# First block: bias vectors loaded as rows and transposed on TensorE, and the query gather/spread through DRAM regrouped into fewer, wider DMAs with the mask rows sent ahead

A Trainium2 kernel in raw Bass, reviewed for correctness before it was run.

## The reference

~~~python
import numpy as np
import jax
import jax.numpy as jnp
def _softmax(x, axis=-1):
    return jax.nn.softmax(x, axis=axis)
def _gelu(x):
    return jax.nn.gelu(x, approximate=True)
def _silu(x):
    return jax.nn.silu(x)
def _sigmoid(x):
    return jax.nn.sigmoid(x)
def _layernorm(x, axis=-1, eps=1e-05):
    m = jnp.mean(x, axis=axis, keepdims=True)
    v = jnp.var(x, axis=axis, keepdims=True)
    return (x - m) / jnp.sqrt(v + eps)
def _scatter_add(tgt, idx, src, axis=0):
    return tgt.at[idx].add(src)
def _segment_sum(src, seg, n):
    return jax.ops.segment_sum(src, seg, n)
kernel_name = 'mk_cond_resid_d2_seqx_r8_5bebac'
def setup_inputs(seed: int=0):
    np.random.seed(seed)
    _w = jnp.asarray
    def _rec_inputs():
        import jax
        import jax.numpy as jnp
        _rk = jax.random.key(seed)
        x = 7.22e-05 + 1 * jax.random.normal(jax.random.fold_in(_rk, 1), (16, 128, 256), jnp.float32)
        _lenS = 128 - jax.random.randint(jax.random.fold_in(_rk, 7), (16,), 0, max(1, 128 // 4) + 1, jnp.int32)
        _lenS2 = 128 - jax.random.randint(jax.random.fold_in(_rk, 8), (16,), 0, max(1, 128 // 4) + 1, jnp.int32)
        cond_2048 = jax.random.bernoulli(jax.random.fold_in(_rk, 11), 0.5063, (16, 256)).astype(jnp.float32)
        return (x, cond_2048)
    x, cond_2048 = _rec_inputs()
    def _L0_cond_setup():
        import jax, jax.numpy as jnp
        import numpy as np
        NH = 8
        NEG = -1e+30
        key = jax.random.key(seed)
        k1, k2, k3, k4 = jax.random.split(key, 4)
        B, D, T = (4, 128, 256)
        x = jax.random.normal(k1, (B, D, T), dtype=jnp.float32)
        mask = jax.random.randint(k2, (B, T), 0, 2).astype(jnp.float32)
        lim = float(np.sqrt(6.0 / (D + D)))
        Wq = jax.random.uniform(k3, (D, D), dtype=jnp.float32, minval=-lim, maxval=lim)
        Wo = jax.random.uniform(k4, (D, D), dtype=jnp.float32, minval=-lim, maxval=lim)
        return {'x': x, 'mask': mask, 'Wq': Wq, 'Wo': Wo}
    _L0_cond_all = _L0_cond_setup()
    _L0_cond_in = {k: v for k, v in _L0_cond_all.items() if k in ('Wq', 'Wo')}
    del _L0_cond_all
    def _L1_cond_setup():
        import jax, jax.numpy as jnp
        import numpy as np
        DIM = 256
        H = 16
        DH = 128
        INNER = H * DH
        MLP = 4 * DIM
        B, T = (2, 256)
        EPS = 1e-06
        def _ln(x):
            mu = jnp.mean(x, axis=-1, keepdims=True)
            var = jnp.var(x, axis=-1, keepdims=True)
            return (x - mu) * jax.lax.rsqrt(var + EPS)
        key = jax.random.key(seed)
        ks = jax.random.split(key, 12)
        s = 0.02
        return {'x': jax.random.normal(ks[0], (B, T, DIM), jnp.float32), 'timestep_embed': jax.random.normal(ks[1], (B, DIM), jnp.float32), 'ada_w': jax.random.normal(ks[2], (DIM, 6 * DIM), jnp.float32) * s, 'ada_b': jnp.zeros((6 * DIM,), jnp.float32), 'qkv_w': jax.random.normal(ks[3], (DIM, 3 * INNER), jnp.float32) * s, 'qkv_b': jnp.zeros((3 * INNER,), jnp.float32), 'out_w': jax.random.normal(ks[4], (INNER, DIM), jnp.float32) * s, 'out_b': jnp.zeros((DIM,), jnp.float32), 'ffn_w1': jax.random.normal(ks[5], (DIM, MLP), jnp.float32) * s, 'ffn_b1': jnp.zeros((MLP,), jnp.float32), 'ffn_w2': jax.random.normal(ks[6], (MLP, DIM), jnp.float32) * s, 'ffn_b2': jnp.zeros((DIM,), jnp.float32)}
    _L1_cond_all = _L1_cond_setup()
    _L1_cond_in = {k: v for k, v in _L1_cond_all.items() if k in ('ada_w', 'ada_b', 'qkv_w', 'qkv_b', 'out_w', 'out_b', 'ffn_w1', 'ffn_b1', 'ffn_w2', 'ffn_b2')}
    del _L1_cond_all
    return {'x': x, 'cond_2048': cond_2048, 'L0_cond_Wq': _L0_cond_in['Wq'], 'L0_cond_Wo': _L0_cond_in['Wo'], 'L1_cond_ada_w': _L1_cond_in['ada_w'], 'L1_cond_ada_b': _L1_cond_in['ada_b'], 'L1_cond_qkv_w': _L1_cond_in['qkv_w'], 'L1_cond_qkv_b': _L1_cond_in['qkv_b'], 'L1_cond_out_w': _L1_cond_in['out_w'], 'L1_cond_out_b': _L1_cond_in['out_b'], 'L1_cond_ffn_w1': _L1_cond_in['ffn_w1'], 'L1_cond_ffn_b1': _L1_cond_in['ffn_b1'], 'L1_cond_ffn_w2': _L1_cond_in['ffn_w2'], 'L1_cond_ffn_b2': _L1_cond_in['ffn_b2']}
def reference(x, cond_2048, L0_cond_Wq, L0_cond_Wo, L1_cond_ada_w, L1_cond_ada_b, L1_cond_qkv_w, L1_cond_qkv_b, L1_cond_out_w, L1_cond_out_b, L1_cond_ffn_w1, L1_cond_ffn_b1, L1_cond_ffn_w2, L1_cond_ffn_b2):
    import jax
    import jax.numpy as jnp
    def _L0_cond_ref(x, mask, Wq, Wo):
        import jax, jax.numpy as jnp
        import numpy as np
        NH = 8
        NEG = -1e+30
        B, D, T = x.shape
        dk = D // NH
        scale = 1.0 / jnp.sqrt(jnp.asarray(dk, x.dtype))
        xt = jnp.transpose(x, (0, 2, 1))
        q = xt @ Wq.T
        qh = q.reshape(B, T, NH, dk).transpose(0, 2, 1, 3)
        scores = scale * jnp.einsum('bhqd,bhkd->bhqk', qh, qh)
        cmask = mask[:, None, None, :]
        rmask = mask[:, None, :, None]
        logits = (scores * cmask + (1.0 - cmask) * NEG) * rmask
        attn = jax.nn.softmax(logits, axis=-1)
        ctx = jnp.einsum('bhqk,bhkd->bhqd', attn, qh)
        ctx = ctx.transpose(0, 2, 1, 3).reshape(B, T, D)
        out = ctx @ Wo.T
        return jnp.transpose(out, (0, 2, 1))
    def _L1_cond_ref(x, timestep_embed, ada_w, ada_b, qkv_w, qkv_b, out_w, out_b, ffn_w1, ffn_b1, ffn_w2, ffn_b2):
        import jax, jax.numpy as jnp
        import numpy as np
        DIM = 256
        H = 16
        DH = 128
        INNER = H * DH
        MLP = 4 * DIM
        B, T = (2, 256)
        EPS = 1e-06
        def _ln(x):
            mu = jnp.mean(x, axis=-1, keepdims=True)
            var = jnp.var(x, axis=-1, keepdims=True)
            return (x - mu) * jax.lax.rsqrt(var + EPS)
        Bc, Tc, D = x.shape
        ada = (timestep_embed @ ada_w + ada_b)[:, None, :]
        shift1, scale1, gate1, shift2, scale2, gate2 = jnp.split(ada, 6, axis=-1)
        x1 = _ln(x) * (1.0 + scale1) + shift1
        qkv = (x1 @ qkv_w + qkv_b).reshape(Bc, Tc, 3, H, DH)
        q, k, v = (qkv[:, :, 0], qkv[:, :, 1], qkv[:, :, 2])
        scale = DH ** (-0.5)
        attn = jnp.einsum('bthd,bshd->bhts', q, k) * scale
        attn = jax.nn.softmax(attn, axis=-1)
        attn_out = jnp.einsum('bhts,bshd->bthd', attn, v).reshape(Bc, Tc, INNER)
        attn_out = attn_out @ out_w + out_b
        x = x + gate1 * attn_out
        x2 = _ln(x) * (1.0 + scale2) + shift2
        h = jax.nn.gelu(x2 @ ffn_w1 + ffn_b1, approximate=False)
        x = x + gate2 * (h @ ffn_w2 + ffn_b2)
        return x
    x = x + _L0_cond_ref(x, cond_2048, L0_cond_Wq, L0_cond_Wo)
    x = x + _L1_cond_ref(x, cond_2048, L1_cond_ada_w, L1_cond_ada_b, L1_cond_qkv_w, L1_cond_qkv_b, L1_cond_out_w, L1_cond_out_b, L1_cond_ffn_w1, L1_cond_ffn_b1, L1_cond_ffn_w2, L1_cond_ffn_b2)
    return x
_drawn_inputs = setup_inputs
def setup_inputs(seed=0):
    import zlib
    import numpy as np
    out = dict(_drawn_inputs(seed))
    spreads = {'L1_cond_ada_b': (0.0, 0.765),
     'L1_cond_qkv_b': (0.0, 0.709),
     'L1_cond_out_b': (0.0, 0.709),
     'L1_cond_ffn_b1': (0.0, 0.8),
     'L1_cond_ffn_b2': (0.0, 0.68)}
    factors = {'L1_cond_qkv_w': 6.023,
     'L1_cond_out_w': 3.813,
     'L1_cond_ffn_w1': 4.302,
     'L1_cond_ffn_w2': 3.969}
    for name, (base, spread) in spreads.items():
        noise = np.random.default_rng([zlib.crc32(name.encode()), seed]).standard_normal(out[name].shape)
        drawn = base * np.exp(spread * noise) if base else spread * noise
        out[name] = jnp.asarray(drawn.astype(out[name].dtype))
    for name, factor in factors.items():
        out[name] = (out[name] * factor).astype(out[name].dtype)
    return out
~~~

## The kernel before

This version passed the check below.

Parts that the change does not touch are left out, as marked.

~~~python
from contextlib import ExitStack
import concourse.bass as bass
from concourse import mybir
ALU = mybir.AluOpType
ACT = mybir.ActivationFunctionType
F32 = mybir.dt.float32
F32R = mybir.dt.float32r
I32 = mybir.dt.int32
AX_X = mybir.AxisListType.X
P = 128
B, T, DIM = 16, 128, 256
NH, DK = 8, 16
UNITS = B // 2 * 4
NEG = -1e30
H, DH = 16, 128
KT = DIM // P
INNER = H * DH
MLP = 4 * DIM
MC = MLP // P
GB = 4
NG = B // GB
GT = GB * T
HP = 32
ROWS_ONE = 48
EPS = 1e-6
QKV_COLS = KT * 3 * INNER
CHUNK = 1024
SC = DH ** -0.5
FFN_BLOCKS = [i * INNER for i in range(4)]
X2_COL = 4 * INNER
LINKS = 12
C_AQ, C_AK, C_BH, C_RA, C_RB, C_CA, C_CB, C_ID = 0, 1, 2, 3, 4, 5, 6, 8
def wait(eng, sem, value):
    if not isinstance(value, int) or value > 0:
        eng.wait_ge(sem, value)
def build(nc, x, cond, Wq, Wo, ada_w, ada_b, qkv_w, qkv_b, out_w, out_b, ffn_w1, ffn_b1, ffn_w2, ffn_b2, consts, out):
    top = ExitStack()
    def sem(name):
        return top.enter_context(nc.semaphore(name))
    def sb(ctx, name, shape, dt=F32):
        return ctx.enter_context(nc.sbuf_tensor(name, shape, dt))
    with top:
        X = sb(top, "X", [P, B, DIM])
        w_hi = sb(top, "w_hi", [P, QKV_COLS], F32R)
        w_lo = sb(top, "w_lo", [P, QKV_COLS], F32R)
        cst = sb(top, "cst", [P, C_ID + P])
        ada = sb(top, "ada", [P, 12, B])
        gb1 = sb(top, "gb1", [P, KT, B])
        gb2 = sb(top, "gb2", [P, KT, B])
        qkvb = sb(top, "qkvb", [P, 3, H])
        qb_s = sb(top, "qb_s", [P, H])
        adab = sb(top, "adab", [P, 12])
        ob = sb(top, "ob", [P, KT])
        b1 = sb(top, "b1", [P, MC])
        b2 = sb(top, "b2", [P, KT])
        ident = cst[:, C_ID:C_ID + P]
        psum = [top.enter_context(nc.psum_tensor(f"bank{i}", [P, 512], F32)) for i in range(2)]
        psum.append(top.enter_context(nc.psum_tensor("pair", [P, 2, 512], F32)))
        ring = top.enter_context(nc.psum_tensor("ring", [P, 4, 512], F32))
        banks = psum[0:2] + [psum[2][:, i, :] for i in range(2)] + [ring[:, i, :] for i in range(4)]
        norm1 = Norm(sem, sb, top, "one")
        dve_n1, pe_n1 = sem("dve_n1"), sem("pe_n1")
        first_block(nc, sem, sb, x, cond, Wq, Wo, ada_w, ada_b, qkv_w, qkv_b, out_b, ffn_b1, ffn_b2,
                    consts, X, w_hi, w_lo, cst, ada, gb1, gb2, qkvb, qb_s, adab, ob, b1, b2, ident, psum, ring,
                    norm1, dve_n1, pe_n1)
        kept = nc.dram_tensor("kept", (B, T, DIM), F32).ap()
        saved, act_x2, dve_x2, pe_f1 = (sem(n) for n in ("saved", "act_x2", "dve_x2", "pe_f1"))
        norm2 = Norm(sem, sb, top, "two")
        x2f = sb(top, "x2f", [P, KT, B * T])
        wo_hi = sb(top, "wo_hi", [P, H * DIM], F32R)
        wo_lo = sb(top, "wo_lo", [P, H * DIM], F32R)
        attention(nc, sem, sb, kept, saved, norm1, dve_n1, pe_n1, norm2, X, w_hi, w_lo, wo_hi, wo_lo, ada, gb1, qkvb,
                  qb_s, ident, banks, out_w, ffn_w1, ffn_w2, x2f, act_x2, dve_x2, pe_f1)
        ffn(nc, sem, sb, kept, norm2, x2f, act_x2, dve_x2, pe_f1, X, w_hi, w_lo, wo_hi, wo_lo, ada, gb2, b1, ident,
            banks, out)
class Norm:
    def __init__(self, sem, sb, ctx, tag):
        self.sums = sb(ctx, f"sums_{tag}", [P, GB])
        self.mean = sb(ctx, f"mean_{tag}", [P, GB])
        self.squares = sb(ctx, f"squares_{tag}", [P, GB])
        self.var = sb(ctx, f"var_{tag}", [P, GB])
        self.half = sb(ctx, f"half_{tag}", [P, GB])
# ... lines 83 to 86 left out
        self.linked = sem(f"linked_{tag}")
def transposed(nc, ident, xn, half, bank):
    for k in range(KT):
        for b in range(2):
            last = nc.tensor.transpose(bank[:, (2 * k + b) * P:(2 * k + b + 1) * P],
                                       xn(2 * half + b)[:, k * P:(k + 1) * P], ident)
    return last
def row_sums(nc, norm, X, g, junk):
# ... lines 95 to 101 left out
def row_squares(nc, act, norm, X, g, junk):
    wait(act, norm.linked, g * LINKS + 1)
    nc.scalar.copy(norm.taken[:, :], norm.mean[:, 0:1])
    for b in range(GB):
        last = nc.scalar.activation(junk(b), X[:, bass.ds(g * GB + b, 1), :].rearrange("p o d -> p (o d)"), ACT.Square,
                                    bias=norm.mean[:, b:b + 1], accum_out=norm.squares[:, b:b + 1])
    last.then_inc(norm.act_squares, 1)
def deviations(dve, norm, g):
# ... lines 110 to 112 left out
    dve.tensor_scalar(norm.half[:, :], norm.var[:, :], -0.5, None, ALU.mult)
    dve.tensor_scalar(norm.rst[:, :].bitcast(I32), norm.var[:, :].bitcast(I32), -0.5, 1597463007.0,
                      ALU.mult, ALU.add).then_inc(norm.linked, 1)
    wait(dve, norm.linked, g * LINKS + 3)
    for i in range(3):
        dve.tensor_tensor(norm.work[:, :], norm.rst[:, :], norm.rst[:, :], ALU.mult).then_inc(norm.linked, 1)
        wait(dve, norm.linked, g * LINKS + 4 + 3 * i)
        dve.tensor_tensor(norm.work[:, :], norm.work[:, :], norm.half[:, :], ALU.mult).then_inc(norm.linked, 1)
        wait(dve, norm.linked, g * LINKS + 5 + 3 * i)
        dve.scalar_tensor_tensor(norm.rst[:, :], norm.work[:, :], 1.5, norm.rst[:, :], ALU.add,
                                 ALU.mult).then_inc(norm.linked, 1)
        wait(dve, norm.linked, g * LINKS + 6 + 3 * i)
def normal_rows(dve, norm, xn, X, g):
    for b in range(GB):
        last = dve.tensor_scalar(xn(b), X[:, bass.ds(g * GB + b, 1), :].rearrange("p o d -> p (o d)"),
                                 norm.mean[:, b:b + 1], norm.rst[:, b:b + 1], ALU.add, ALU.mult)
    return last
def first_block(nc, sem, sb, x, cond, Wq, Wo, ada_w, ada_b, qkv_w, qkv_b, out_b, ffn_b1, ffn_b2,
                consts, X, w_hi, w_lo, cst, ada, gb1, gb2, qkvb, qb_s, adab, ob, b1, b2, ident, psum, ring,
                norm1, dve_n1, pe_n1):
    NGR = UNITS // 4
    LAST = 4 * (NGR - 1) + 8
    LQ = 16 * 16
    vbank, tbank = psum[0], psum[1]
    O = psum[2]
    with ExitStack() as ctx:
        wT = sb(ctx, "wT", [P, 2, P])
        wq_h = sb(ctx, "wq_h", [P, P], F32R)
        wq_l = sb(ctx, "wq_l", [P, P], F32R)
        identr = sb(ctx, "identr", [P, P], F32R)
        cndT = sb(ctx, "cndT", [P, KT, B])
        mb = sb(ctx, "mb", [P, 2, 512])
        nb = sb(ctx, "nb", [1, 2, 512])
        xm = sb(ctx, "xm", [P, 512])
        xh = sb(ctx, "xh", [P, 512], F32R)
        xl = sb(ctx, "xl", [P, 512], F32R)
        qh = sb(ctx, "qh", [P, 512], F32R)
        ql = sb(ctx, "ql", [P, 512], F32R)
        QS = sb(ctx, "QS", [P, 2, 4, 512], F32R)
        KS = sb(ctx, "KS", [P, 2, 4, 512], F32R)
        mx = sb(ctx, "mx", [P, 4, 2], F32R)
        pt = sb(ctx, "pt", [P, 2, 2, 2, 512])
        V = sb(ctx, "V", [P, 2, 4, NH, HP])
        late = sb(ctx, "late", [P, 2048])
        rin = sb(ctx, "rin", [P, 2, 2 * NH])
        stage = sb(ctx, "stage", [P, 2, CHUNK])
        oT = late[:, 0:1024].rearrange("p (b n) -> p b n", b=2)
        ctxs = late[:, 1024:1536].rearrange("p (i n) -> p i n", i=4)
        ctxT = late[:, 1536:2048]
        first = pt[:, 0, :, :, :].rearrange("p a s n -> p (a s n)")
        wqo = first[:, 0:2 * P].rearrange("p (i n) -> p i n", i=2)
        cnd = first[0:B, 512:512 + DIM]
        aw = [late[:, 0:6 * DIM], pt[:, 1, :, :, :].rearrange("p a s n -> p (a s n)")[:, 0:6 * DIM]]
        l_cst, l_small, l_w, l_x0, l_x1, l_x, l_ada = (sem(n) for n in (
            "l_cst", "l_small", "l_w", "l_x0", "l_x1", "l_x", "l_ada"))
        l_mb = [sem("l_mb0"), sem("l_mb1")]
        l_q = [sem("l_q0"), sem("l_q1")]
        l_qd = [sem("l_qd0"), sem("l_qd1")]
        qd = nc.dram_tensor("qd", (2, 2, P, 512), F32).ap()
        l_st = [sem("l_st0"), sem("l_st1")]
        act_set, dve_set, set_done, pool_set, pe_wT, pe_ada, ada_done = (sem(n) for n in (
            "act_set", "dve_set", "set_done", "pool_set", "pe_wT", "pe_ada", "ada_done"))
        pool_m, pool_x, pe_q, act_q1, dve_ql, pe_v, act_v = (sem(n) for n in (
            "pool_m", "pool_x", "pe_q1", "act_q1", "dve_ql", "pe_v", "act_v"))
        pe_s, dve_max, pe_sh, act_exp, pe_pv = (sem(n) for n in ("pe_s", "dve_max", "pe_sh", "act_exp", "pe_pv"))
        act_o, pe_oT, dve_rin, dve_ctx, pe_ctxT, act_ctxT, pe_out, dve_x, act_hi, pool_lo = (sem(n) for n in (
            "act_o", "pe_oT", "dve_rin", "dve_ctx", "pe_ctxT", "act_ctxT", "pe_out", "dve_x", "act_hi", "pool_lo"))
        qkv_v = qkv_w.rearrange("(k p) n -> p k n", p=P)
        CHUNKS = QKV_COLS // CHUNK
        def normal(b):
            return mb[:, b // 2, b % 2 * DIM:(b % 2 + 1) * DIM]
        def tail_of(n, lag):
            g, r = divmod(n - lag, 4)
            return g if r == 0 and 0 <= g < NGR else None
        with nc.Block() as block:
            @block.sync
            def _(sp):
                def mask(g):
                    if g >= 2:
                        sp.wait_ge(pool_x, g - 1)
                        sp.wait_ge(l_q[g % 2], LQ * (g // 2))
                    src = cond[2 * g:2 * g + 2, :].rearrange("b d -> (b d)").partition_broadcast(P)
                    sp.dma_start(mb[:, g % 2, :], src).then_inc(l_mb[g % 2], 16)
                def gather(g):
                    sp.wait_ge(act_q1, g + 1)
                    sp.dma_start(qd[g % 2, 0], qh[:, :].bitcast(F32)).then_inc(l_qd[g % 2], 16)
                    sp.wait_ge(dve_ql, g + 1)
                    sp.dma_start(qd[g % 2, 1], ql[:, :].bitcast(F32)).then_inc(l_qd[g % 2], 16)
                def spread(g):
                    sp.wait_ge(l_qd[g % 2], 32 * (g // 2 + 1))
                    for dst, parts in ((QS, (0, 0, 1)), (KS, (0, 1, 0))):
                        for c, part in enumerate(parts):
                            v = qd[g % 2, part].rearrange("(j s d) n -> s d j n", s=2, d=DK)
                            for s in range(2):
                                r = 64 * s + DK * c
                                sp.dma_start(dst[r:r + DK, g % 2, :, :].bitcast(F32), v[s]).then_inc(l_q[g % 2], 16)
                    for dst, row in ((QS, mb), (KS, nb)):
                        for s in range(2):
                            r = 64 * s + ROWS_ONE
                            sp.dma_start(dst[r:r + 1, g % 2, :, :].bitcast(F32),
                                         row[0:1, g % 2, None, :].to_broadcast([1, 4, 512])).then_inc(l_q[g % 2], 16)
                def weights(c):
                    if c >= 2:
                        sp.wait_ge(pool_lo, 2 * (c - 1))
                    k, n = divmod(c, 3 * INNER // CHUNK)
                    sp.dma_start(stage[:, c % 2, :], qkv_v[:, k, n * CHUNK:(n + 1) * CHUNK]).then_inc(l_st[c % 2], 16)
                sp.dma_start(wqo[:, 0, :], Wq).then_inc(l_w, 16)
                sp.dma_start(cst[:, :], consts).then_inc(l_cst, 16)
                mask(0)
                sp.dma_start(X[:, 0:2, :], x[0:2].rearrange("b p d -> p b d")).then_inc(l_x0, 16)
                sp.dma_start(wqo[:, 1, :], Wo).then_inc(l_w, 16)
                sp.dma_start(cnd, cond).then_inc(l_w, 16)
                for k in range(KT):
                    sp.dma_start(aw[k], ada_w[k * P:(k + 1) * P, :]).then_inc(l_ada, 16)
                mask(1)
                sp.dma_start(X[:, 2:4, :], x[2:4].rearrange("b p d -> p b d")).then_inc(l_x1, 16)
                sp.dma_start(X[:, 4:B, :], x[4:B].rearrange("b p d -> p b d")).then_inc(l_x, 16)
                gather(0)
                spread(0)
                for dst, src, n in ((adab, ada_b, 12), (ob, out_b, KT), (b1, ffn_b1, MC), (b2, ffn_b2, KT)):
                    sp.dma_start(dst[:, :], src.rearrange("(n p) -> p n", p=P),
                                 allow_slow_non_contiguous=True).then_inc(l_small, 16)
                sp.dma_start(qkvb[:, :, :], qkv_b.rearrange("(s h p) -> p s h", s=3, p=P),
                             allow_slow_non_contiguous=True).then_inc(l_small, 16)
                weights(0)
                weights(1)
                for g in range(NGR - 1):
                    gather(g + 1)
                    if g + 2 < NGR:
                        mask(g + 2)
                    spread(g + 1)
                    for c in (2 * g + 2, 2 * g + 3):
                        if c < CHUNKS:
                            weights(c)
            @block.gpsimd
            def _(pool):
                def masked(g):
                    wait(pool, pool_x, g)
                    wait(pool, l_mb[g % 2], 16 * (g // 2 + 1))
                    pool.wait_ge((l_x0, l_x1, l_x)[min(g, 2)], 16)
                    pool.tensor_tensor(xm[:, :].rearrange("p (b d) -> p b d", b=2), X[:, 2 * g:2 * g + 2, :],
                                       mb[:, g % 2, :].rearrange("p (b d) -> p b d", b=2),
                                       ALU.mult).then_inc(pool_m, 1)
                    wait(pool, pool_m, 2 * g + 1)
                    wait(pool, pe_q, g)
                    pool.tensor_copy(xh[:, :], xm[:, :]).then_inc(pool_m, 1)
                    wait(pool, pool_m, 2 * g + 2)
                    pool.tensor_tensor(xl[:, :], xm[:, :], xh[:, :].bitcast(F32), ALU.subtract)
                    pool.tensor_scalar(nb[:, g % 2, :], mb[0:1, g % 2, :], -NEG * DK ** 0.5, NEG * DK ** 0.5,
                                       ALU.mult, ALU.add).then_inc(pool_x, 1)
                masked(0)
                pool.memset(V[:, :, :, :, DK + 1:HP], 0.0)
                pool.memset(V[:, :, :, :, DK:DK + 1], 1.0).then_inc(pool_set, 1)
                for n in range(UNITS):
                    if n % 4 == 0 and n // 4 + 1 < NGR:
                        masked(n // 4 + 1)
                    if n < 2 * CHUNKS:
                        wait(pool, act_hi, n + 1)
                        pool.tensor_tensor(w_lo[:, n * 512:(n + 1) * 512],
                                           stage[:, n // 2 % 2, n % 2 * 512:n % 2 * 512 + 512],
                                           w_hi[:, n * 512:(n + 1) * 512].bitcast(F32),
                                           ALU.subtract).then_inc(pool_lo, 1)
            @block.tensor
            def _(pe):
                def project(g):
                    wait(pe, pool_x, g + 1)
                    wait(pe, act_v, g)
                    products(nc, vbank[:, :], lambda k: wq_h[:, :], lambda k: wq_l[:, :], lambda k: xh[:, :],
                             lambda k: xl[:, :], True, True, range(1)).then_inc(pe_q, 1)
                def values(g):
                    wait(pe, act_q1, g + 1)
                    wait(pe, dve_ql, g + 1)
                    for bk in range(4):
                        last = nc.tensor.matmul(vbank[:, bk * P:(bk + 1) * P],
                                                X[:, 2 * g + bk // 2, bk % 2 * P:(bk % 2 + 1) * P], wT[:, 0, :],
                                                start=True, stop=True)
                    last.then_inc(pe_v, 1)
                def modulations(part):
                    for m in range(3 * part, 3 * part + 3):
                        for k in range(KT):
# ... lines 293 to 295 left out
                def scores(n, b):
                    g, j = divmod(n, 4)
                    if j == 0 and b == 0:
                        pe.wait_ge(l_q[g % 2], LQ * (g // 2 + 1))
                    wait(pe, act_exp, 4 * (n - 1) + 2 * b + 2)
                    for kt in range(2):
# ... lines 302 to 309 left out
                def shift(n, b):
                    for s in range(2):
                        wait(pe, dve_max, 4 * n + 2 * b + s + 1)
                        for qt in range(2):
                            out = ring[:, 2 * b + s, :].rearrange("p (k q) -> p k q", k=2)[:, :, qt * P:(qt + 1) * P]
                            last = nc.tensor.matmul(out, mx[:, 2 * b + s, qt:qt + 1].to_broadcast([P, P]),
                                                    identr[:, None, :].to_broadcast([P, 2, P]),
                                                    start=False, stop=True, skip_group_check=True)
                        last.then_inc(pe_sh, 1)
                def pv(n, kt):
                    g, j = divmod(n, 4)
                    col = j % 2 * 256
                    for b in range(2):
                        for s in range(2):
                            row = (2 * s + b) * HP
                            last = nc.tensor.matmul(O[row:row + HP, j // 2, col:col + 256],
                                                    V[:, g % 2, b * 2 + kt, 2 * j + s, :],
                                                    pt[:, n % 2, b, s, kt * 256:kt * 256 + 256],
                                                    start=(kt == 0), stop=(kt == 1))
                    if kt == 1:
                        last.then_inc(pe_pv, 1)
                pe.wait_ge(l_cst, 16)
                pe.wait_ge(l_w, 48)
                for i in range(2):
                    nc.tensor.transpose(tbank[:, i * P:(i + 1) * P], wqo[:, i, :], ident)
                for k in range(KT):
                    last = nc.tensor.transpose(tbank[:, 256 + k * B:256 + (k + 1) * B], cnd[:, k * P:(k + 1) * P],
                                               ident[0:B, 0:B])
                last.then_inc(pe_wT, 1)
                pe.wait_ge(act_set, 1)
                pe.wait_ge(dve_set, 1)
                project(0)
                values(0)
                pe.wait_ge(l_ada, 32)
                modulations(0)
                modulations(1)
                for n in range(LAST + 1):
                    if n < UNITS:
                        scores(n, 0)
                    if n == 0:
                        modulations(2)
                    if 0 <= n - 1 < UNITS:
                        shift(n - 1, 1)
                    for t in range(2):
                        g = tail_of(n, 5 + t)
                        if g is not None:
                            wait(pe, act_o, 2 * g + t + 1)
                            if t == 0:
                                wait(pe, dve_x, g)
                                if g == 0:
                                    pe.wait_ge(ada_done, 1)
                            else:
                                wait(pe, dve_ctx, 2 * g + 1)
                            for qt in range(2):
                                for jj in range(2):
                                    last = nc.tensor.transpose(tbank[:, (2 * qt + jj) * P:(2 * qt + jj + 1) * P],
                                                               oT[:, t, (2 * jj + qt) * P:(2 * jj + qt + 1) * P], ident)
                            last.then_inc(pe_oT, 1)
                    g = tail_of(n, 7)
                    if g is not None:
                        wait(pe, dve_ctx, 2 * g + 2)
                        for i in range(4):
                            last = nc.tensor.transpose(tbank[:, i * P:(i + 1) * P], ctxs[:, i, :], ident)
                        last.then_inc(pe_ctxT, 1)
                    g = tail_of(n, 8)
                    if g is not None:
                        wait(pe, act_ctxT, g + 1)
                        nc.tensor.matmul(tbank[:, :], wT[:, 1, :], ctxT, start=True, stop=True).then_inc(pe_out, 1)
                    if n % 4 == 1 and n // 4 + 1 < NGR:
                        project(n // 4 + 1)
# ... lines 380 to 395 left out
                    if n == UNITS + 1:
                        pe.wait_ge(dve_n1, 1)
                        pe.wait_ge(act_exp, 4 * UNITS)
                        for half in range(2):
                            transposed(nc, ident, normal, half, (vbank, ring[:, 0, :])[half]).then_inc(pe_n1, 1)
            @block.scalar
            def _(act):
                act.wait_ge(l_cst, 16)
                nc.scalar.copy(identr[:, :], ident)
                act.wait_ge(pe_wT, 1)
                nc.scalar.copy(wq_h[:, :], tbank[:, 0:P]).then_inc(act_set, 1)
                def queries(g):
                    wait(act, pe_q, g + 1)
                    nc.scalar.copy(qh[:, :], vbank[:, :]).then_inc(act_q1, 1)
                def values(g):
                    wait(act, pe_v, g + 1)
                    if g == 0:
                        act.wait_ge(pool_set, 1)
                    nc.scalar.copy(V[:, g % 2, :, :, 0:DK],
                                   vbank[:, :].rearrange("p (k h d) -> p k h d", k=4, h=NH)).then_inc(act_v, 1)
                def exponentials(n, b):
                    if b == 0:
# ... lines 418 to 420 left out
                    for s in range(2):
                        wait(act, pe_sh, 4 * n + 2 * b + s + 1)
                        nc.scalar.activation(pt[:, n % 2, b, s, :], ring[:, 2 * b + s, :], ACT.Exp,
                                             scale=DK ** -0.5).then_inc(act_exp, 1)
                def sums(g, half):
                    wait(act, pe_pv, 4 * g + 2 * half + 2)
# ... lines 427 to 433 left out
                for n in range(LAST + 1):
# ... lines 435 to 445 left out
                    if g is not None:
                        wait(act, pe_ctxT, g + 1)
                        nc.scalar.copy(ctxT, tbank[:, :]).then_inc(act_ctxT, 1)
                    if n % 4 == 3 and n // 4 + 1 < NGR:
                        values(n // 4 + 1)
                    if n < 2 * CHUNKS:
                        wait(act, l_st[n // 2 % 2], 16 * (n // 4 + 1))
                        nc.scalar.copy(w_hi[:, n * 512:(n + 1) * 512],
                                       stage[:, n // 2 % 2, n % 2 * 512:n % 2 * 512 + 512]).then_inc(act_hi, 1)
                    if n < UNITS:
                        exponentials(n, 0)
                    if n == UNITS - 4:
                        act.wait_ge(pool_x, NGR)
                        act.wait_ge(l_q[(NGR - 1) % 2], LQ * (NGR // 2))
                        act.wait_ge(dve_x, 2)
                        row_sums(nc, norm1, X, 0, normal)
                    if n == UNITS - 3:
                        row_squares(nc, act, norm1, X, 0, normal)
            @block.vector
            def _(dve):
                count = [0]
                def chain(ins):
                    count[0] += 1
                    ins.then_inc(set_done, 1)
                    dve.wait_ge(set_done, count[0])
                def low(g):
                    wait(dve, act_q1, g + 1)
                    dve.tensor_tensor(ql[:, :], vbank[:, :], qh[:, :].bitcast(F32), ALU.subtract).then_inc(dve_ql, 1)
                def maxima(n, b):
                    for s in range(2):
                        wait(dve, pe_s, 4 * n + 2 * b + s + 1)
                        dve.tensor_reduce(mx[:, 2 * b + s, :], ring[:, 2 * b + s, :].rearrange("p (k q) -> p k q", k=2),
                                          AX_X, ALU.max, negate=True).then_inc(dve_max, 1)
                def modulated():
                    dve.wait_ge(pe_ada, 4)
                    dve.wait_ge(l_small, 80)
                    chain(dve.tensor_tensor(ada[:, :, :], tbank[:, 0:12 * B].rearrange("p (m b) -> p m b", m=12),
                                            adab[:, :, None].to_broadcast([P, 12, B]), ALU.add))
                    chain(dve.tensor_scalar(ada[:, 2:4, :], ada[:, 2:4, :], 1.0, None, ALU.add))
                    chain(dve.tensor_scalar(ada[:, 8:10, :], ada[:, 8:10, :], 1.0, None, ALU.add))
                    chain(dve.tensor_tensor(gb1[:, :, :], ada[:, 4:6, :], ob[:, :, None].to_broadcast([P, KT, B]),
                                            ALU.mult))
                    chain(dve.tensor_tensor(gb2[:, :, :], ada[:, 10:12, :], b2[:, :, None].to_broadcast([P, KT, B]),
                                            ALU.mult))
                    dve.tensor_scalar(qb_s[:, :], qkvb[:, 0, :], SC, None, ALU.mult).then_inc(ada_done, 1)
                dve.wait_ge(pe_wT, 1)
                dve.wait_ge(act_set, 1)
                dve.tensor_tensor(wq_l[:, :], tbank[:, 0:P], wq_h[:, :].bitcast(F32), ALU.subtract)
                dve.tensor_copy(cndT[:, :, :], tbank[:, 256:256 + KT * B].rearrange("p (k n) -> p k n", k=KT))
                dve.tensor_copy(wT[:, :, :], tbank[:, 0:256].rearrange("p (i n) -> p i n", i=2)).then_inc(dve_set, 1)
                low(0)
                for n in range(LAST + 1):
                    if n < UNITS:
                        maxima(n, 0)
# ... lines 500 to 503 left out
                    for t in range(2):
                        g = tail_of(n, 5 + t)
                        if g is not None:
                            wait(dve, pe_oT, 2 * g + t + 1)
                            ov = tbank[:, :].rearrange("p (h d) -> p h d", d=HP)
                            dve.reciprocal(rin[:, t, :], ov[:, :, DK]).then_inc(dve_rin, 1)
                            wait(dve, dve_rin, 2 * g + t + 1)
                            wait(dve, pe_ctxT, g)
# ... lines 512 to 529 left out
                    if n == UNITS:
                        deviations(dve, norm1, 0)
                        normal_rows(dve, norm1, normal, X, 0).then_inc(dve_n1, 1)
def products(nc, bank, w_hi, w_lo, x_hi, x_lo, start, stop, ks):
    terms = [(w, x, k) for k in ks for w, x in ((w_hi, x_hi), (w_hi, x_lo), (w_lo, x_hi))]
    for i, (w, x, k) in enumerate(terms):
        last = nc.tensor.matmul(bank, w(k), x(k), start=(start and i == 0), stop=(stop and i == len(terms) - 1))
    return last
def split_input(w_hi, w_lo):
    return [w[:, X2_COL:X2_COL + KT * B * T].rearrange("p (k t) -> p k t", k=KT) for w in (w_hi, w_lo)]
def hidden(nc, bank, w_hi, w_lo, gn, cn):
    x2 = split_input(w_hi, w_lo)
    return products(nc, bank[:, :],
# ... lines 543 to 546 left out
def attention(nc, sem, sb, kept, saved, norm1, dve_n1, pe_n1, norm2, X, w_hi, w_lo, wo_hi, wo_lo, ada, gb1, qkvb,
              qb_s, ident, banks, out_w, ffn_w1, ffn_w2, x2f, act_x2, dve_x2, pe_f1):
    UN = NG * H
    Qb, Kb, Vb, Sb, Tb, Ob = banks[0:6]
    Yb = banks[6:8]
    with ExitStack() as ctx:
# ... lines 553 to 555 left out
        Q = sb(ctx, "Q", [P, 2, GT])
        K = sb(ctx, "K", [P, 2, GT])
        V = sb(ctx, "Vv", [P, 2, GB, 2 * DH])
# ... lines 559 to 595 left out
        with nc.Block() as block:
# ... lines 597 to 619 left out
            def _(pe):
                pe.wait_ge(act_m1, 1)
                pe.wait_ge(dve_m1, 1)
                def project(bank, part, hd):
                    def w(t):
                        return lambda k: t[:, k * 3 * INNER + part * INNER + hd * DH:
# ... lines 626 to 628 left out
                def step(g, h):
# ... lines 630 to 643 left out
                    if isinstance(g, int) and g == NG and h == 0:
                        hidden(nc, Kb, w_hi, w_lo, 0, 1).then_inc(pe_f1, 1)
                    if n is not None:
                        wait(pe, act_q, n + 1)
# ... lines 648 to 667 left out
                    if isinstance(g, int) and g == NG - 1 and h == H - 1:
                        pe.wait_ge(dve_x2, 1)
                        pe.wait_ge(pool_flo, 4)
                        pe.wait_ge(act_k, UN)
                        hidden(nc, Qb, w_hi, w_lo, 0, 0).then_inc(pe_f1, 1)
                    if h in (2, 3) and group(g - 1):
                        wait(pe, act_y, g)
# ... lines 675 to 683 left out
                    if h in N1 and group(g) and group(g + 1):
                        wait(pe, dve_n1, g + 2)
                        transposed(nc, ident, xn, h - N1[0], Tb).then_inc(pe_n1, 1)
                    if h in N2 and group(g) and group(g - 1):
                        wait(pe, dve_n2, g)
                        transposed(nc, ident, xn, h - N2[0], Tb).then_inc(pe_n2, 1)
                    if nxt is not None:
                        project(Kb, 1, hn).then_inc(pe_k, 1)
# ... lines 692 to 717 left out
            def _(act):
                def modulate(dst, b0, scale, shift, done, bank=Tb):
                    for k in range(KT):
                        for b in range(2):
# ... lines 722 to 727 left out
                def step(g, h):
# ... lines 729 to 742 left out
                    if isinstance(g, int) and g == NG - 1 and h == H - 1:
                        act.wait_ge(pe_vv, UN)
                        act.wait_ge(dve_m2, NG - 1)
                        nc.scalar.copy(split_input(w_hi, w_lo)[0][:, :, 0:GT], x2f[:, :, 0:GT]).then_inc(act_x2, 1)
                    if isinstance(g, int) and g == NG and h == 1:
                        nc.scalar.activation(norm2.taken[:, :], norm2.mean[:, 0:1], ACT.Gelu)
# ... lines 749 to 756 left out
                    if prev is not None:
                        wait(act, pe_o, prev + 1)
                        nc.scalar.activation(oh[:, :], Ob[:, :], ACT.Identity,
                                             bias=qkvb[:, 2, (h - 1) % H:(h - 1) % H + 1]).then_inc(act_oh, 1)
                    if h == N1[0] and group(g) and group(g + 1):
                        wait(act, pe_n1, 2 * g + 3)
# ... lines 763 to 768 left out
                    if nxt is not None:
# ... lines 770 to 773 left out
                        nc.scalar.activation(K[:, hn % 2, :], Kb[:, :], ACT.Identity,
                                             bias=qkvb[:, 1, hn:hn + 1]).then_inc(act_k, 1)
                    if group(g) and group(g + 1):
                        if h == N1[0] - 4:
# ... lines 778 to 794 left out
                    if isinstance(g, int) and g == NG - 1 and h >= H - 8:
# ... lines 796 to 799 left out
                        c0 = FFN_BLOCKS[i // 2] + i % 2 * 512
                        nc.scalar.copy(w_hi[:, c0:c0 + 512], raw[:, :]).then_inc(act_fhi, 1)
                run(act, step)
            @block.vector
            def _(dve):
                def modulate(dst, b0, scale, shift, done):
                    for k in range(KT):
                        for b in range(2):
# ... lines 808 to 813 left out
                def step(g, h):
# ... lines 815 to 830 left out
                    if n is not None:
                        wait(dve, pe_sc, n + 1)
                        dve.tensor_reduce(nm[:, h % 2, :], Sb[:, :].rearrange("p (b k) -> p b k", b=GB), AX_X,
                                          ALU.max, negate=True).then_inc(dve_mx, 1)
                        if isinstance(g, int) and g == NG - 1 and h == H - 1:
                            dve.wait_ge(act_x2, 1)
# ... lines 837 to 900 left out
def ffn(nc, sem, sb, kept, norm2, x2f, act_x2, dve_x2, pe_f1, X, w_hi, w_lo, wo_hi, wo_lo, ada, gb2, b1, ident, banks,
        out):
    UN = NG * MC
# ... lines 904 to 906 left out
    with ExitStack() as ctx:
# ... lines 908 to 937 left out
        with nc.Block() as block:
            @block.tensor
            def _(pe):
                def step(g, c):
# ... lines 942 to 944 left out
                    if nxt is not None and not (isinstance(g, int) and g == -1):
                        if cn == 0:
                            wait(pe, dve_x2, gn + 1)
                        wait(pe, act_g, nxt - 1)
                        hidden(nc, Hb[c % 2], w_hi, w_lo, gn, cn).then_inc(pe_f1, 1)
                    if m is not None:
                        wait(pe, dve_hl, m + 1)
# ... lines 952 to 978 left out
            def _(act):
# ... lines 980 to 982 left out
                def step(g, c):
                    if c == 0 and group(g - 1):
                        wait(act, pe_f2, MC * g)
                        for b in range(GB):
                            last = nc.scalar.activation(yg[:, 0, b * T:(b + 1) * T], Yb[0][:, b * T:(b + 1) * T],
# ... lines 988 to 991 left out
                    if nxt is not None:
# ... lines 993 to 995 left out
                        nc.scalar.activation(hf[:, c % 2, :], Hb[c % 2][:, :], ACT.Gelu,
                                             bias=b1[:, cn:cn + 1]).then_inc(act_g, 1)
                        wait(act, act_g, nxt + 1)
                        nc.scalar.copy(hid[0][:, cn % 4, :], hf[:, c % 2, :]).then_inc(act_hh, 1)
# ... lines 1000 to 1017 left out
            def _(dve):
# ... lines 1019 to 1023 left out
                def step(g, c):
                    if c == 0 and group(g - 1):
                        wait(dve, pe_f2, MC * g)
                        for b in range(GB):
                            last = dve.tensor_scalar(yg[:, 1, b * T:(b + 1) * T], Yb[1][:, b * T:(b + 1) * T],
# ... lines 1029 to 1073 left out
_INS = ["x", "cond_2048", "L0_cond_Wq", "L0_cond_Wo", "L1_cond_ada_w", "L1_cond_ada_b", "L1_cond_qkv_w",
# ... lines 1075 to 1088 left out
def kernel(**inputs):
# ... lines 1090 to 1095 left out
    for name in _INS:
        a = _np.ascontiguousarray(inputs[name])
        arrays[f"in_{name}_dram"] = a
        args.append(nc.dram_tensor(f"in_{name}_dram", a.shape, _mybir.dt.from_np(a.dtype), kind="ExternalInput").ap())
    arrays["stack_constants"] = constants(_np)
    args.append(nc.dram_tensor("stack_constants", (P, C_ID + P), F32, kind="ExternalInput").ap())
    out = nc.dram_tensor("out_dram", (B, T, DIM), F32, kind="ExternalOutput").ap()
# ... lines 1103 to 1106 left out
~~~

## The change

The five bias vectors used to be loaded with slow element-strided DMAs. They are now loaded as 72 contiguous rows into idle scratch, transposed once on TensorE, and copied into one `bias` tile whose slices replace the old tiles. The split queries are written to DRAM four times per group (hi, hi, lo, hi), so each half of `QS` and `KS` is filled by one 48-partition DMA instead of three 16-partition ones. The mask rows of `QS` and `KS` depend only on the masks, so they are sent as soon as GpSimd has made them, before the queries exist. DMA count and latency on the path to the first scores should fall.

~~~diff
--- before.py
+++ after.py
@@ -21,8 +21,9 @@
 NG = B // GB
 GT = GB * T
 HP = 32
 ROWS_ONE = 48
+BIASES = 12 + KT + MC + KT + 3 * H
 EPS = 1e-6
 QKV_COLS = KT * 3 * INNER
 CHUNK = 1024
 SC = DH ** -0.5
@@ -46,23 +47,21 @@
         cst = sb(top, "cst", [P, C_ID + P])
         ada = sb(top, "ada", [P, 12, B])
         gb1 = sb(top, "gb1", [P, KT, B])
         gb2 = sb(top, "gb2", [P, KT, B])
-        qkvb = sb(top, "qkvb", [P, 3, H])
         qb_s = sb(top, "qb_s", [P, H])
-        adab = sb(top, "adab", [P, 12])
-        ob = sb(top, "ob", [P, KT])
-        b1 = sb(top, "b1", [P, MC])
-        b2 = sb(top, "b2", [P, KT])
+        bias = sb(top, "bias", [P, BIASES])
+        adab, ob, b1, b2, qkvb = (bias[:, i:j] for i, j in ((0, 12), (12, 14), (14, 22), (22, 24), (24, BIASES)))
+        qkvb = qkvb.rearrange("p (s h) -> p s h", s=3)
         ident = cst[:, C_ID:C_ID + P]
         psum = [top.enter_context(nc.psum_tensor(f"bank{i}", [P, 512], F32)) for i in range(2)]
         psum.append(top.enter_context(nc.psum_tensor("pair", [P, 2, 512], F32)))
         ring = top.enter_context(nc.psum_tensor("ring", [P, 4, 512], F32))
         banks = psum[0:2] + [psum[2][:, i, :] for i in range(2)] + [ring[:, i, :] for i in range(4)]
         norm1 = Norm(sem, sb, top, "one")
         dve_n1, pe_n1 = sem("dve_n1"), sem("pe_n1")
         first_block(nc, sem, sb, x, cond, Wq, Wo, ada_w, ada_b, qkv_w, qkv_b, out_b, ffn_b1, ffn_b2,
-                    consts, X, w_hi, w_lo, cst, ada, gb1, gb2, qkvb, qb_s, adab, ob, b1, b2, ident, psum, ring,
+                    consts, X, w_hi, w_lo, cst, ada, gb1, gb2, bias, qkvb, qb_s, adab, ob, b2, ident, psum, ring,
                     norm1, dve_n1, pe_n1)
         kept = nc.dram_tensor("kept", (B, T, DIM), F32).ap()
         saved, act_x2, dve_x2, pe_f1 = (sem(n) for n in ("saved", "act_x2", "dve_x2", "pe_f1"))
         norm2 = Norm(sem, sb, top, "two")
@@ -127,13 +126,13 @@
         last = dve.tensor_scalar(xn(b), X[:, bass.ds(g * GB + b, 1), :].rearrange("p o d -> p (o d)"),
                                  norm.mean[:, b:b + 1], norm.rst[:, b:b + 1], ALU.add, ALU.mult)
     return last
 def first_block(nc, sem, sb, x, cond, Wq, Wo, ada_w, ada_b, qkv_w, qkv_b, out_b, ffn_b1, ffn_b2,
-                consts, X, w_hi, w_lo, cst, ada, gb1, gb2, qkvb, qb_s, adab, ob, b1, b2, ident, psum, ring,
+                consts, X, w_hi, w_lo, cst, ada, gb1, gb2, bias, qkvb, qb_s, adab, ob, b2, ident, psum, ring,
                 norm1, dve_n1, pe_n1):
     NGR = UNITS // 4
     LAST = 4 * (NGR - 1) + 8
-    LQ = 16 * 16
+    LQ = 8 * 16
     vbank, tbank = psum[0], psum[1]
     O = psum[2]
     with ExitStack() as ctx:
         wT = sb(ctx, "wT", [P, 2, P])
@@ -161,15 +160,16 @@
         ctxT = late[:, 1536:2048]
         first = pt[:, 0, :, :, :].rearrange("p a s n -> p (a s n)")
         wqo = first[:, 0:2 * P].rearrange("p (i n) -> p i n", i=2)
         cnd = first[0:B, 512:512 + DIM]
+        bias_rows = first[0:BIASES, 1024:1024 + P]
         aw = [late[:, 0:6 * DIM], pt[:, 1, :, :, :].rearrange("p a s n -> p (a s n)")[:, 0:6 * DIM]]
         l_cst, l_small, l_w, l_x0, l_x1, l_x, l_ada = (sem(n) for n in (
             "l_cst", "l_small", "l_w", "l_x0", "l_x1", "l_x", "l_ada"))
         l_mb = [sem("l_mb0"), sem("l_mb1")]
         l_q = [sem("l_q0"), sem("l_q1")]
         l_qd = [sem("l_qd0"), sem("l_qd1")]
-        qd = nc.dram_tensor("qd", (2, 2, P, 512), F32).ap()
+        qd = nc.dram_tensor("qd", (2, NH, 4, DK, 512), F32).ap()
         l_st = [sem("l_st0"), sem("l_st1")]
         act_set, dve_set, set_done, pool_set, pe_wT, pe_ada, ada_done = (sem(n) for n in (
             "act_set", "dve_set", "set_done", "pool_set", "pe_wT", "pe_ada", "ada_done"))
         pool_m, pool_x, pe_q, act_q1, dve_ql, pe_v, act_v = (sem(n) for n in (
@@ -192,26 +192,29 @@
                         sp.wait_ge(pool_x, g - 1)
                         sp.wait_ge(l_q[g % 2], LQ * (g // 2))
                     src = cond[2 * g:2 * g + 2, :].rearrange("b d -> (b d)").partition_broadcast(P)
                     sp.dma_start(mb[:, g % 2, :], src).then_inc(l_mb[g % 2], 16)
-                def gather(g):
-                    sp.wait_ge(act_q1, g + 1)
-                    sp.dma_start(qd[g % 2, 0], qh[:, :].bitcast(F32)).then_inc(l_qd[g % 2], 16)
-                    sp.wait_ge(dve_ql, g + 1)
-                    sp.dma_start(qd[g % 2, 1], ql[:, :].bitcast(F32)).then_inc(l_qd[g % 2], 16)
-                def spread(g):
-                    sp.wait_ge(l_qd[g % 2], 32 * (g // 2 + 1))
-                    for dst, parts in ((QS, (0, 0, 1)), (KS, (0, 1, 0))):
-                        for c, part in enumerate(parts):
-                            v = qd[g % 2, part].rearrange("(j s d) n -> s d j n", s=2, d=DK)
-                            for s in range(2):
-                                r = 64 * s + DK * c
-                                sp.dma_start(dst[r:r + DK, g % 2, :, :].bitcast(F32), v[s]).then_inc(l_q[g % 2], 16)
+                def rows(g):
+                    sp.wait_ge(pool_x, g + 1)
                     for dst, row in ((QS, mb), (KS, nb)):
                         for s in range(2):
                             r = 64 * s + ROWS_ONE
                             sp.dma_start(dst[r:r + 1, g % 2, :, :].bitcast(F32),
                                          row[0:1, g % 2, None, :].to_broadcast([1, 4, 512])).then_inc(l_q[g % 2], 16)
+                def gather(g):
+                    q = qd[g % 2]
+                    sp.wait_ge(act_q1, g + 1)
+                    for c in (0, 1, 3):
+                        sp.dma_start(q[:, c], qh[:, :].bitcast(F32)).then_inc(l_qd[g % 2], 16)
+                    sp.wait_ge(dve_ql, g + 1)
+                    sp.dma_start(q[:, 2], ql[:, :].bitcast(F32)).then_inc(l_qd[g % 2], 16)
+                def spread(g):
+                    v = qd[g % 2].rearrange("(j s) c d n -> s (c d) j n", s=2)
+                    sp.wait_ge(l_qd[g % 2], 64 * (g // 2 + 1))
+                    for dst, c in ((KS, 1), (QS, 0)):
+                        for s in range(2):
+                            sp.dma_start(dst[64 * s:64 * s + 3 * DK, g % 2, :, :].bitcast(F32),
+                                         v[s, DK * c:DK * (c + 3)]).then_inc(l_q[g % 2], 16)
                 def weights(c):
                     if c >= 2:
                         sp.wait_ge(pool_lo, 2 * (c - 1))
                     k, n = divmod(c, 3 * INNER // CHUNK)
@@ -221,23 +224,25 @@
                 mask(0)
                 sp.dma_start(X[:, 0:2, :], x[0:2].rearrange("b p d -> p b d")).then_inc(l_x0, 16)
                 sp.dma_start(wqo[:, 1, :], Wo).then_inc(l_w, 16)
                 sp.dma_start(cnd, cond).then_inc(l_w, 16)
+                row = 0
+                for src in (ada_b, out_b, ffn_b1, ffn_b2, qkv_b):
+                    n = src.shape[0] // P
+                    sp.dma_start(bias_rows[row:row + n, :], src.rearrange("(n p) -> n p", p=P)).then_inc(l_small, 16)
+                    row += n
                 for k in range(KT):
                     sp.dma_start(aw[k], ada_w[k * P:(k + 1) * P, :]).then_inc(l_ada, 16)
                 mask(1)
                 sp.dma_start(X[:, 2:4, :], x[2:4].rearrange("b p d -> p b d")).then_inc(l_x1, 16)
                 sp.dma_start(X[:, 4:B, :], x[4:B].rearrange("b p d -> p b d")).then_inc(l_x, 16)
+                rows(0)
                 gather(0)
                 spread(0)
-                for dst, src, n in ((adab, ada_b, 12), (ob, out_b, KT), (b1, ffn_b1, MC), (b2, ffn_b2, KT)):
-                    sp.dma_start(dst[:, :], src.rearrange("(n p) -> p n", p=P),
-                                 allow_slow_non_contiguous=True).then_inc(l_small, 16)
-                sp.dma_start(qkvb[:, :, :], qkv_b.rearrange("(s h p) -> p s h", s=3, p=P),
-                             allow_slow_non_contiguous=True).then_inc(l_small, 16)
                 weights(0)
                 weights(1)
                 for g in range(NGR - 1):
+                    rows(g + 1)
                     gather(g + 1)
                     if g + 2 < NGR:
                         mask(g + 2)
                     spread(g + 1)
@@ -339,8 +344,10 @@
                 pe.wait_ge(act_set, 1)
                 pe.wait_ge(dve_set, 1)
                 project(0)
                 values(0)
+                pe.wait_ge(l_small, 80)
+                nc.tensor.transpose(tbank[:, 12 * B:12 * B + BIASES], bias_rows, ident[0:BIASES, 0:BIASES])
                 pe.wait_ge(l_ada, 32)
                 modulations(0)
                 modulations(1)
                 for n in range(LAST + 1):
@@ -477,9 +484,9 @@
                         dve.tensor_reduce(mx[:, 2 * b + s, :], ring[:, 2 * b + s, :].rearrange("p (k q) -> p k q", k=2),
                                           AX_X, ALU.max, negate=True).then_inc(dve_max, 1)
                 def modulated():
                     dve.wait_ge(pe_ada, 4)
-                    dve.wait_ge(l_small, 80)
+                    chain(dve.tensor_copy(bias[:, :], tbank[:, 12 * B:12 * B + BIASES]))
                     chain(dve.tensor_tensor(ada[:, :, :], tbank[:, 0:12 * B].rearrange("p (m b) -> p m b", m=12),
                                             adab[:, :, None].to_broadcast([P, 12, B]), ALU.add))
                     chain(dve.tensor_scalar(ada[:, 2:4, :], ada[:, 2:4, :], 1.0, None, ALU.add))
                     chain(dve.tensor_scalar(ada[:, 8:10, :], ada[:, 8:10, :], 1.0, None, ALU.add))
~~~

## The check

The check is the build for the chip, then a run in the instruction-level simulator with its race detector on. The run must end, and the outputs must be finite and agree with the reference within bounds. The ways it can end:

A. it passes
B. a data race: two accesses to the same memory (SBUF, PSUM or DRAM) that nothing orders, a PSUM bank conflict among them
C. a semaphore race: a wait that different increments can meet, or an increment or clear that is not ordered with a wait and can change what the wait sees
D. deadlock or hang: instructions wait on each other for ever, whether the build finds the cycle, the simulator stops, or the run times out
E. NaN or inf turns up in an output or on the way
F. wrong values: finite, but they differ from the reference by more than the check allows
G. a read of memory that was never written or still holds another tile's data, or an access out of bounds
H. the build refuses the kernel: no space, an operand or instruction that the hardware rules do not allow, or a check of the builder such as low-precision accumulation
I. the chip stops the program with an error

## The review, before the run

**Bias path.**
- Row counts are 12, 2, 8, 2 and 48, which sum to `BIASES` = 72. The order matches the slices, and row 24 + 16s + h matches the `p (s h)` view.
- Five DMAs give 80, and PE waits `l_small` 80 before the transpose.
- `bias_rows` is columns 1024:1152 of `pt[:, 0]`, clear of `wqo` (0:256) and `cnd` (512:768). The first overwrite is `exponentials(0, 1)`, which waits on `pe_sh` increments that PE posts after the transpose.
- The transpose fills `tbank` columns 192:264, and modulations fill 0:192. A later `start` clears written-bits, not data; `values` already relies on this within one bank.
- Earlier `tbank` readers are closed by `act_set` and `dve_set`. DVE copies after `pe_ada` 4, inside `chain`, and PE reuses the bank only after `ada_done`. Safe.

**Query layout.** Copies 0..3 hold hi, hi, lo, hi. QS takes 0..2 (hi, hi, lo) and KS takes 1..3 (hi, lo, hi), as before. `(c d)` merges, since c steps 16·512. The result is [48, 4, 512] on both sides.

**Counts.**
- `l_qd` gets 4·16 = 64 per group, and the wait is 64·(g//2+1).
- `l_q` gets four row DMAs plus four spread DMAs, 128 = `LQ`.
- `rows(g+2)` cannot raise `l_q[g%2]` early, because `mask(g+2)` first waits for all of group g on SP.
- No deadlock: `rows(g+1)` needs `masked(g+1)`, whose mask and weights were issued earlier on SP.

**Reuse of `qh`, `ql`, `qd`, `mb`, `nb`.** `project(g+1)` follows `scores(4g, 0)`, which waits for the whole `l_q` of group g. Masks and `nb` are held by the `l_q` wait in `mask`. Safe.

**Builder.** `q[:, c]` is [8, 16, 512] while `qh[:, :]` is [128, 512]. Element counts and order agree, but the shapes differ, and every other visible DMA has equal shapes. A strict shape check would refuse it.

**Least trusted: `rows(g)` overwriting row 48 of each half of `QS`/`KS[:, g%2]`.** PE reads this buffer in the scores of group g-2, units 4g-8 to 4g-5.

Previously these writes sat in `spread(g)`, behind `sp.wait_ge(act_q1, g + 1)`. That implies `project(g)` at PE step 4g-3, after every score of group g-2. Now only `sp.wait_ge(pool_x, g + 1)` stands before them.

What `pool_x` proves:
- `masked(g)` waits `pe_q` ≥ g, so `project(g-1)` at PE step 4g-7 is done. That leaves batch 1 of unit 4g-7 and units 4g-6 and 4g-5 open.
- GpSimd is in order, so `w_lo` for n = 4g-5 is behind it, hence `act_hi` ≥ 4g-4. For g up to 6, `weights(2g-1)` on SP gives the same bound.
- ACT step 4g-5 therefore passed its `ctxT` copy, `values(g-1)` and, very likely, `exponentials(4g-6, 1)`. The last waits on `shift(4g-6, 1)`, issued after `scores(4g-5, 0)`.

What remains is `scores(4g-5, 1)`, which comes later in that PE step, after the tails. For g = 2 this is unit 3, batch 1, against `rows(2)`; the pattern repeats up to g = 7. The row DMA covers all four j and all 512 columns, so the bytes overlap.

Only `pe_v` could close it. ACT waits `pe_v` ≥ g before that `act_hi`, but this helps only if PE issues `values(g-1)` after `scores(4g-5, 1)`. That line is in the omitted part. Placed next to `project`, or one step earlier, it leaves the read and the write unordered.

In practice GpSimd's 512-column work probably puts the DMA after the read, so values would likely stay right. A detector that follows semaphores would still report it.

**Numerics.** fp32 transposes against an identity and the same products; no change expected.

Chances: A 34, B 45, C 1, D 1, E 1, F 2, G 1, H 14, I 1.

Forecast: B

## The result

The version failed with a data race.

~~~text
RaceCondition: Single-core race (core 0)
WRITE(QS) without proper synchronization with prior op READ(QS) which is PE instruction #122, but this WRITE is only synchronized with PE instructions through #111. The current op is SDMA packets on HWDGE queue of SP (qSPDynamicHW) engines 0,1,2,3 (#45 on engine 0).
Prior Instruction I-527 :  PE Matmult out=[dt.float32@ring_set+1280:[[2048, 128], [1, 256]]] in=[dt.float32r@QS_set+1792:[[4096, 49], [1, 256]], dt.float32r@KS_set+1920:[[4096, 49], [1, 128]]] start_tensor_calc=False stop_tensor_calc=True tile_size=(64, 128) tile_position=(0, 0)  update:S[pe_s]++1
Current Instruction I-110 :  SP DMACopy wait:S[pool_x]>=3 out=[dt.float32@QS_set+196608:[[4096, 1], [512, 4], [1, 512]]] in=[dt.float32@mb_set:[[1024, 1], [0, 4], [1, 512]]] queue=qSPDynamicHW mode=Copy oob_is_err=True cce_op=AluOpType.bypass single_packet=False ant_dge_precooked=False  update:S[l_q0]+=16
~~~

## The repair

A later version passed the same check. Against the failing version:

~~~diff
--- before.py
+++ after.py
@@ -189,18 +189,20 @@
             def _(sp):
                 def mask(g):
                     if g >= 2:
                         sp.wait_ge(pool_x, g - 1)
                         sp.wait_ge(l_q[g % 2], LQ * (g // 2))
                     src = cond[2 * g:2 * g + 2, :].rearrange("b d -> (b d)").partition_broadcast(P)
                     sp.dma_start(mb[:, g % 2, :], src).then_inc(l_mb[g % 2], 16)
                 def rows(g):
                     sp.wait_ge(pool_x, g + 1)
+                    if g >= 2:
+                        sp.wait_ge(pe_s, 16 * (g - 1))
                     for dst, row in ((QS, mb), (KS, nb)):
                         for s in range(2):
                             r = 64 * s + ROWS_ONE
                             sp.dma_start(dst[r:r + 1, g % 2, :, :].bitcast(F32),
                                          row[0:1, g % 2, None, :].to_broadcast([1, 4, 512])).then_inc(l_q[g % 2], 16)
                 def gather(g):
                     q = qd[g % 2]
                     sp.wait_ge(act_q1, g + 1)
                     for c in (0, 1, 3):
~~~

## Why

**The fault.** `rows(g)` writes row 48 of both halves of `QS` and `KS` in slot `g % 2`. That slot was last used by group g-2. The only wait inside `rows` is `sp.wait_ge(pool_x, g + 1)`, which says that the sources `mb` and `nb` are ready. It does not say that PE has stopped reading the destinations.

Before the change the same four DMAs stood at the end of `spread(g)`, and `gather(g)` on the same queue had already waited `act_q1` ≥ g+1. ACT posts that count after `pe_q` ≥ g+1, which comes from `project(g)` at PE step 4g-3. All scores of group g-2 end at unit 4g-5, so they come earlier in PE order. Sending the rows ahead of the queries dropped that order.

**Reading the message.** The write waits on `S[pool_x]>=3`, so it is `rows(2)`. Its offset 196608 is 48·4096: row 48 of `QS`, slot 0, s = 0. It covers four j and all 512 columns.

The read starts at `QS` offset 1792 = 3·512 + 256, which is slot 0, j = 3, columns 256 onward. It spans 49 partitions, so it includes row 48. Its output offset 1280 = 2·512 + 256 is ring bank 2, hence b = 1 and s = 0. The `KS` offset 1920 = 3·512 + 256 + 128 gives kt = 1. Slot 0 at that time can only hold group 0, because group 2 needs these very rows. The read is therefore in `scores(3, 1)`.

**Why the wait on `pool_x` falls short.** `pool_x` ≥ 3 means `masked(2)` is done. Inside it, `wait(pool, pe_q, g)` reaches `project(1)`, issued in PE step 1. GpSimd's earlier `act_hi` waits push the bound further, as far as the `w_hi` copy in ACT step 3. The tool puts the whole bound at PE #111, short of the read at #122.

The other row DMAs have the same gap: QS with s = 1, and both `KS` rows. So do groups 3 to 7, since NGR is 8. The tool reported one case; the others are inferred from the code shown, part of which is left out, and no run tests them.

**The repair.** One wait was added, `sp.wait_ge(pe_s, 16 * (g - 1))`, under `if g >= 2`. DVE's wait `4 * n + 2 * b + s + 1` shows that `pe_s` rises four times a unit, hence 16 a group. Groups 0 to g-2 make 16·(g-1), so the wait passes only when the last score product of group g-2 has completed. For g = 2 that is 16, the end of unit 3.

This cures the fault: it orders the write after the exact reads that use the slot. In the code shown, the scores waited for need no load that SP issues after this wait, and the repaired version ran to its end. The first two groups fill fresh slots and need no wait for an earlier reader.

The bias rows, their transpose, the new `qd` layout, the 48-partition spreads, `LQ` and the `l_qd` counts have nothing to do with it. They are unchanged in the version that passed.

**Not settled.** Part of the PE loop is left out, so which operation is #111 is not shown. Nor is it shown whether the failing version's numbers would have been right in the simulated timing.

## On a chip

The hazard is real on a chip: "Trainium Architecture — The Big Picture" in the Trainium skill says that engines run in parallel, ordered only by semaphores, and that unsynchronised access to the same memory is a real hazard. By the code, an early DMA would mix group g's mask rows into scores of group g-2, giving wrong but probably finite outputs. Whether the DMA would ever arrive that early is not shown.

## The review in hindsight

The review named the fault, the buffer and the trip: "For g = 2 this is unit 3, batch 1, against `rows(2)`". The offsets in the message decode to exactly that read and that write.

The deciding step was to ask what the moved DMAs had been standing behind. It noted that `sp.wait_ge(act_q1, g + 1)` had implied `project(g)`. It then worked out how far `pool_x` reaches through `pe_q`, the GpSimd order and `act_hi`, instead of stopping at the weakest bound. That left one batch of one unit, and the review said that only an omitted placement of `values` could close it.

Two remarks went beyond the code shown. The remark "very likely, `exponentials(4g-6, 1)`" rested on omitted lines but was marked as likely. The remark "values would likely stay right" is a guess about timing that no run tests.

The builder doubt over `q[:, c]` against `qh[:, :]` came to nothing: the failing version was built and reached the race detector, and the repair left those lines alone.

## What to carry to other kernels

When a load is moved earlier, list every order its old position gave it for free, and check that the new wait covers both ends: the source is ready and the last reader of the destination slot is done. A producer's semaphore shows the first and need not show the second. For a slot used every second group, check for a wait that shows the last read done, for example on the reader's own count, worked out as increments per unit times units up to the last read, and check that the last reading instruction itself, or a later compute instruction of that engine, carries the final increment. Chains through other engines may fall a few instructions short, as this one did, and the race detector reported it.
